# A change to a kernel

A Trainium2 kernel in raw Bass. Each change is traced through the code before it is run; then its result is given, and at the end why.

## The inputs

The reference program's inputs, by name, type and shape:

~~~text
x: float32 [6250, 128]
src: int32 [200000]
dst: int32 [200000]
L0_gnn_w: float32 [256, 128]
L0_gnn_a: float32 [128, 1]
L1_gnn_W: float32 [128, 128]
L1_gnn_A_left: float32 [4, 32, 1]
L1_gnn_A_right: float32 [4, 32, 1]
L1_gnn_residual_projection: float32 [128, 128]
~~~

## The kernel

This version passes the check below. Parts that the changes do not touch are left out, as marked.

~~~python
from contextlib import ExitStack
import concourse.bass as bass
from concourse import mybir
F32 = mybir.dt.float32
BF16 = mybir.dt.bfloat16
I32 = mybir.dt.int32
U32 = mybir.dt.uint32
ALU = mybir.AluOpType
ACT = mybir.ActivationFunctionType
AX = mybir.AxisListType
RMAX = bass.bass_isa.ReduceOp.max
P = 128
C = 128
HEADS = 4
D = C // HEADS
ALPHA = 0.2
LN_EPS = 1e-5
SM_EPS = 1e-8
NEVER = -1e30
EP = 125
W_T = 36
WIN = P * W_T
GT = 4
STEP = 16
class Stage(ExitStack):
    def __init__(self, nc):
        super().__init__()
        self.nc, self.semaphores = nc, []
    def semaphore(self, name):
        self.semaphores.append(self.nc.alloc_semaphore(name))
        return self.semaphores[-1]
    def __exit__(self, *error):
        closed = super().__exit__(*error)
        if error[0] is None and self.semaphores:
            self.nc.clear_and_free_semaphores(self.semaphores)
            self.nc.all_engine_barrier()
        return closed
def groups_of(n):
    return [(a, min(GT, n - a)) for a in range(0, n, GT)]
class Chain:
    def __init__(self, eng, sem, per=0):
        self.eng, self.sem, self.per, self.n, self.base, self.it = eng, sem, per, 0, 0, None
    def enter(self, it):
        self.base, self.n, self.it = self.n, 0, it
    def leave(self, iters):
        assert self.n == self.per, (self.n, self.per)
        self.n, self.it, self.base = self.base + self.per * iters, None, 0
    def mark(self, ins):
        self.n += 1
        ins.then_inc(self.sem, 1)
        return self.n
    def wait(self, n):
        self.eng.wait_ge(self.sem, n if self.it is None else self.it * self.per + (self.base + n))
    def link(self, ins):
        self.wait(self.mark(ins))
def split3(nc, chain, value, hi, mid, lo, rest):
    chain.link(nc.vector.tensor_copy(hi, value))
    chain.link(nc.vector.tensor_tensor(rest, value, hi, ALU.subtract))
    chain.link(nc.vector.tensor_copy(mid, rest))
    return nc.vector.tensor_tensor(lo, rest, mid, ALU.subtract)
def place_windows(nc, k, src, dst):
    E = dst.shape[0]
    T, NS = E // EP, E // EP // STEP
    NW = k.NW
    with Stage(nc) as ctx:
        def sb(name, shape, dt=F32):
            return ctx.enter_context(nc.sbuf_tensor(name, shape, dt))
        dst_i = sb("win_dst_all", [P, T], I32)
        dst_f = sb("win_dst_sample", [P, NS])
        less = sb("win_less", [P, k.NW, NS], BF16)
        count = sb("win_count", [P, k.NW])
        thr = k.thr
        off_f = sb("win_off_f", [P, NW])
        off_i = sb("win_off_i", [P, NW], I32)
        ws = sb("win_src", [P, NW, W_T], I32)
        wd = sb("win_dst", [P, NW, W_T], I32)
        wi = sb("win_int", [P, NW, W_T], I32)
# ... lines 78 to 80 left out
        psum = ctx.enter_context(nc.psum_tensor("win_psum", [P, NW], F32))
        s = {n: ctx.semaphore("win_" + n) for n in
             ("loaded", "chain", "counted", "summed", "offsets", "src_read", "dst_read", "padded")}
        with nc.Block() as block:
            @block.sync
            def _(sp):
                sp.dma_start(dst_i[0:EP, :], dst.rearrange("(p t) -> p t", p=EP)).then_inc(s["loaded"], 16)
                sp.wait_ge(s["offsets"], 1)
                sp.wait_ge(s["padded"], 1)
                with sp.Fori(0, k.NI) as j:
                    o = sp.value_load(off_i[0:1, bass.ds(j, 1)], min_val=0, max_val=E - WIN)
                    sp.dma_start(ws[:, bass.ds(j, 1), :], src[bass.ds(o, WIN)].rearrange("(p a t) -> p a t", p=P, a=1)
# ... lines 93 to 95 left out
            def _(act):
                act.wait_ge(s["offsets"], 1)
                act.wait_ge(s["padded"], 1)
                with act.Fori(0, k.NI) as j:
                    o = act.value_load(off_i[0:1, bass.ds(j, 1)], min_val=0, max_val=E - WIN)
                    act.dma_start(wd[:, bass.ds(j, 1), :], dst[bass.ds(o, WIN)].rearrange("(p a t) -> p a t", p=P, a=1)
# ... lines 102 to 104 left out
            def _(pe):
                pe.wait_ge(s["counted"], 1)
                nc.tensor.matmul(psum[:], k.ones[0:EP, :], count[0:EP, :], start=True, stop=True).then_inc(s["summed"], 1)
            @block.vector
            def _(dve):
# ... lines 110 to 116 left out
                nc.vector.tensor_reduce(count[0:EP], less[0:EP], AX.X, ALU.add).then_inc(s["counted"], 1)
                dve.wait_ge(s["summed"], 1)
                ch.link(nc.vector.tensor_scalar(off_f[:], psum[:], float(STEP), -float(STEP), ALU.mult, ALU.add))
                ch.link(nc.vector.tensor_scalar(off_f[:], off_f[:], 0.0, float(E - WIN), ALU.max, ALU.min))
# ... lines 121 to 128 left out
                ch.link(nc.vector.tensor_scalar(f3[:], f1[:], float(P), None, ALU.is_lt))
# ... lines 130 to 137 left out
def project_parts(nc, k, tag, X, weights, split, NB, parts, plain):
    width = weights.shape[1]
    with Stage(nc) as ctx:
        def sb(name, shape, dt=F32):
            return ctx.enter_context(nc.sbuf_tensor(f"{tag}_{name}", shape, dt))
# ... lines 143 to 151 left out
        with nc.Block() as block:
            @block.vector
            def _(dve):
# ... lines 155 to 157 left out
                with dve.Fori(0, NB // 2) as it:
                    for h in range(2):
                        dve.wait_ge(turned[h], it + 1)
                        nc.vector.tensor_copy(xb[:, h:h + 1, :], X[:, bass.ds(it * 2 + h, 1), :]
# ... lines 162 to 204 left out
def bin_and_score(nc, k, pq, a_col, e0, den_out):
    NI, NW = k.NI - 1, k.NW
# ... lines 207 to 212 left out
    with Stage(nc) as ctx:
        def sb(name, shape, dt=F32):
            return ctx.enter_context(nc.sbuf_tensor(f"p1_{name}", shape, dt))
        def ps(name, shape, dt=F32):
            return ctx.enter_context(nc.psum_tensor(f"p1_{name}", shape, dt))
# ... lines 218 to 257 left out
        def dve_bin(ch, dve, piece, n, m, h):
            first = isinstance(n, int)
            if piece == 0:
                if not first:
                    dve.wait_ge(b_base, m)
                    dve.wait_ge(b_slot, m)
                nc.vector.tensor_tensor(oh_part, binrow[:], key_at(k.key, n).unsqueeze(1).to_broadcast([P, NI, W_T]),
                                        ALU.is_equal).then_inc(b_oh, 1)
# ... lines 266 to 271 left out
            if piece == 3:
                dve.wait_ge(b_pick, m + 1)
                nc.vector.tensor_reduce(rank[:], picked.rearrange("p b t -> p t b"), AX.X, ALU.add).then_inc(b_rank, 1)
                dve.wait_ge(b_rank, m + 1)
            if piece in (4, 5):
                a, b = (0, W_T // 2) if piece == 4 else (W_T // 2, W_T)
                ins = nc.vector.tensor_tensor(
                    lanes[:, a:b, :], k.iota1_b[:].unsqueeze(1).to_broadcast([P, b - a, P]),
                    rank[:, a:b].unsqueeze(2).to_broadcast([P, b - a, P]), ALU.is_equal)
                if piece == 5:
                    ins.then_inc(b_lane, 1)
            if piece == 6:
                dve.wait_ge(b_slot, m + 1)
                ch.link(nc.vector.tensor_scalar(slot[:, h].rearrange("p a b -> p (a b)"), slots, -1.0, None, ALU.add))
                for a, arr in ((0, k.SLs), (1, k.SLd)):
                    out = arr[:, bass.ds(n, 1), 0:NI] if not first else arr[:, n:n + 1, 0:NI]
# ... lines 288 to 313 left out
        with nc.Block() as block:
            @block.vector
            def _(dve):
# ... lines 317 to 323 left out
                nc.vector.memset(e0[:], 0.0)
# ... lines 325 to 341 left out
                with dve.Fori(0, L) as it:
                    ch.enter(it)
                    for s in range(K2 + 4):
                        if s < K2:
# ... lines 346 to 352 left out
                            nc.vector.tensor_tensor(ohs[:, h, i0:i0 + w, :], iota4,
                                                    slot[:, h, 0, i0:i0 + w].unsqueeze(2).to_broadcast([P, w, P]),
                                                    ALU.is_equal)
                            nc.vector.tensor_tensor(ohd[:, gp, 0:w, :], iota4,
                                                    slot[:, h, 1, i0:i0 + w].unsqueeze(2).to_broadcast([P, w, P]),
                                                    ALU.is_equal).then_inc(gen[gp], 1)
# ... lines 359 to 362 left out
                        if s == NG + 4 or s == K2 + 3:
# ... lines 364 to 367 left out
                            nc.vector.tensor_copy(e0[:, bass.ds(it * 2 + h, 1), 0:NI], e.unsqueeze(1))
# ... lines 369 to 371 left out
                nc.vector.tensor_reduce(den_out[:, 0:NI], dps[:, 0:3 * NI].rearrange("p (i q) -> p i q", q=3), AX.X, ALU.add)
# ... lines 373 to 480 left out
def layer0_sums(nc, k, xs, e0, S):
    NI = k.NI - 1
# ... lines 483 to 485 left out
    with Stage(nc) as ctx:
        def sb(name, shape, dt=F32):
            return ctx.enter_context(nc.sbuf_tensor(f"p2_{name}", shape, dt))
        def ps(name, shape, dt=F32):
            return ctx.enter_context(nc.psum_tensor(f"p2_{name}", shape, dt))
# ... lines 491 to 500 left out
        with nc.Block() as block:
            @block.vector
            def _(dve):
# ... lines 504 to 506 left out
                with dve.Fori(0, L) as it:
                    for s in range(K2 + 3):
                        if s < K2:
# ... lines 510 to 514 left out
                            nc.vector.tensor_tensor(ohs[:, gp, 0:w, :], k.iota[:].unsqueeze(1).to_broadcast([P, w, P]),
                                                    win[:, h, 0, i0:i0 + w].unsqueeze(2).to_broadcast([P, w, P]),
                                                    ALU.is_equal)
                            for i in range(w):
                                ins = nc.vector.tensor_scalar(ohd[:, gp, i, :], k.iota[:], win[:, h, 1, i0 + i:i0 + i + 1],
                                                              win[:, h, 2, i0 + i:i0 + i + 1], ALU.is_equal, ALU.mult)
                            ins.then_inc(gen[gp], 1)
                        if s == NG + 2 or s == K2 + 2:
# ... lines 523 to 525 left out
                            nc.vector.tensor_copy(S[:, bass.ds(it * 2 + h, 1), :], acc[:, h, 0:C].unsqueeze(1)
# ... lines 527 to 556 left out
            def _(act):
# ... lines 558 to 560 left out
                with act.Fori(0, L) as it:
                    for s in range(K2):
# ... lines 563 to 565 left out
                        if s in STAGE:
# ... lines 567 to 572 left out
                            nc.scalar.copy(win[:, v, 2, :], one(e0[:, bass.ds(n, 1), 0:NI])).then_inc(staged[v], 1)
# ... lines 574 to 577 left out
def layer1_scores(nc, k, hp, s1):
    NI = k.NI - 1
# ... lines 580 to 583 left out
    with Stage(nc) as ctx:
        def sb(name, shape, dt=F32):
            return ctx.enter_context(nc.sbuf_tensor(f"p3_{name}", shape, dt))
        def ps(name, shape, dt=F32):
            return ctx.enter_context(nc.psum_tensor(f"p3_{name}", shape, dt))
# ... lines 589 to 603 left out
        with nc.Block() as block:
            @block.vector
            def _(dve):
                ch = Chain(dve, chain, 2 * 2)
                nc.vector.memset(s1[:, :, NI:, :], 0.0)
# ... lines 609 to 611 left out
                with dve.Fori(0, L) as it:
                    ch.enter(it)
                    for s in range(K2 + 3):
                        if s < K2:
# ... lines 616 to 620 left out
                            for a in range(2):
                                ins = nc.vector.tensor_tensor(
                                    oh[:, gp, a, 0:w, :], k.iota_b[:].unsqueeze(1).to_broadcast([P, w, P]),
                                    win[:, h, a, i0:i0 + w].unsqueeze(2).to_broadcast([P, w, P]), ALU.is_equal)
                            ins.then_inc(gen[gp], 1)
                        if s == NG + 2 or s == K2 + 2:
# ... lines 627 to 629 left out
                            for bank, a, b in ((0, 0, FIRST), (1, FIRST, NI)):
                                ins = nc.vector.tensor_reduce(
                                    sm[:, a:b, :], sp_[:, h, bank, 0:(b - a) * HP].rearrange(
                                        "p (i q e) -> p i e q", q=3, e=HEADS), AX.X, ALU.add)
                            ch.link(ins)
                            ch.link(nc.vector.scalar_tensor_tensor(
                                out=s1[:, bass.ds(it * 2 + h, 1), 0:NI, :].rearrange("p a i e -> p (a i e)"),
# ... lines 637 to 641 left out
            def _(pe):
# ... lines 643 to 645 left out
                with pe.Fori(0, L) as it:
                    for s in range(K2 + 1):
# ... lines 648 to 657 left out
                        if s >= 1:
# ... lines 659 to 665 left out
                            for q in range(w):
# ... lines 667 to 669 left out
                                nc.tensor.matmul(o, oht[:, gp, 0, q, :], hp[:, i, :, C:C + HEADS], start=True, stop=False)
# ... lines 671 to 673 left out
            def _(act):
# ... lines 675 to 677 left out
                with act.Fori(0, L) as it:
                    for s in range(K2):
# ... lines 680 to 682 left out
                        if s in STAGE:
# ... lines 684 to 690 left out
                            nc.scalar.copy(htw[:, v], one(hp[:, bass.ds(n, 1), :, C + HEADS:C + 2 * HEADS])
# ... lines 692 to 696 left out
def layer1_weights(nc, k, s1, pen):
    with Stage(nc) as ctx:
        s = {n: ctx.semaphore("p3b_" + n) for n in ("chain", "top", "all", "neg")}
        top = ctx.enter_context(nc.sbuf_tensor("p3b_top", [P, 2], F32))
        A = k.NI
        flat = s1[:, 0:A].rearrange("p a i e -> p (a i e)")
        with nc.Block() as block:
            @block.vector
            def _(dve):
                ch = Chain(dve, s["chain"])
                ch.link(nc.vector.tensor_scalar(pen[:, 0:A], k.SLs[:, 0:A], 0.0, NEVER, ALU.is_lt, ALU.mult))
                v = s1[:, 0:A].rearrange("p a i e -> p (a i) e")
                ch.link(nc.vector.tensor_tensor(v, v, pen[:, 0:A].rearrange("p a i -> p (a i)").unsqueeze(2)
                                                .to_broadcast([P, A * k.NI, HEADS]), ALU.add))
                nc.vector.tensor_reduce(top[:, 0:1], flat, AX.X, ALU.max).then_inc(s["top"], 1)
                dve.wait_ge(s["all"], 1)
                nc.vector.tensor_scalar(top[:, 1:2], top[:, 1:2], -1.0, None, ALU.mult).then_inc(s["neg"], 1)
            @block.gpsimd
            def _(pool):
                pool.wait_ge(s["top"], 1)
                nc.gpsimd.partition_all_reduce(top[:, 1:2], top[:, 0:1], P, RMAX).then_inc(s["all"], 1)
            @block.scalar
            def _(act):
                act.wait_ge(s["neg"], 1)
                nc.scalar.activation(flat, flat, ACT.Exp, bias=top[:, 1:2])
def layer1_sums(nc, k, hp, s1, S, den4):
    NI = k.NI - 1
# ... lines 724 to 727 left out
    with Stage(nc) as ctx:
        def sb(name, shape, dt=F32):
            return ctx.enter_context(nc.sbuf_tensor(f"p4_{name}", shape, dt))
        def ps(name, shape, dt=F32):
            return ctx.enter_context(nc.psum_tensor(f"p4_{name}", shape, dt))
# ... lines 733 to 746 left out
        with nc.Block() as block:
            @block.vector
            def _(dve):
# ... lines 750 to 753 left out
                with dve.Fori(0, L) as it:
                    for s in range(K2 + 4):
                        if s < K2:
# ... lines 757 to 761 left out
                            nc.vector.tensor_tensor(ohd[:, gp, 0:w, :], k.iota_b[:].unsqueeze(1).to_broadcast([P, w, P]),
                                                    win[:, h, 1, i0:i0 + w].unsqueeze(2).to_broadcast([P, w, P]),
                                                    ALU.is_equal).then_inc(gen[gp], 1)
                        if 0 <= s - 2 < K2:
# ... lines 766 to 771 left out
                            nc.vector.tensor_tensor(ohs[:, gp, 0:w, :], k.iota[:].unsqueeze(1).to_broadcast([P, w, P]),
                                                    win[:, h, 0, i0:i0 + w].unsqueeze(2).to_broadcast([P, w, P]),
                                                    ALU.is_equal)
# ... lines 775 to 779 left out
                        if s == NG + 3 or s == K2 + 3:
# ... lines 781 to 783 left out
                            nc.vector.tensor_copy(S[:, bass.ds(it * 2 + h, 1), :], acc[:, h, 0:C].unsqueeze(1))
                            nc.vector.tensor_copy(den4[:, bass.ds(it * 2 + h, 1), :], acc[:, h, C:CW].unsqueeze(1)
                                                  ).then_inc(kept[h], 1)
            @block.tensor
            def _(pe):
# ... lines 789 to 792 left out
                with pe.Fori(0, L) as it:
                    for s in range(K2 + 2):
# ... lines 795 to 802 left out
                        if 0 <= s - 1 < K2:
# ... lines 804 to 809 left out
                            for i in range(w):
                                for q in range(3):
                                    ins = nc.tensor.matmul(gps[:, gp, i * P:(i + 1) * P], oht[:, gp, i, :],
                                                           hp[:, i0 + i, q, 0:C], start=(q == 0), stop=(q == 2))
# ... lines 814 to 828 left out
            def _(act):
# ... lines 830 to 833 left out
                with act.Fori(0, L) as it:
                    for s in range(K2 + 1):
                        if s < K2:
# ... lines 837 to 839 left out
                            if s in STAGE:
# ... lines 841 to 846 left out
                                nc.scalar.copy(wgt[:, v], s1[:, 0:NI, bass.ds(n, 1), :].rearrange("p a b e -> p a (b e)")
# ... lines 848 to 862 left out
class General:
    def __init__(self, nc, k, ctx, tag, src, dst):
        self.tag = tag
        self.T = src.shape[0] // EP
# ... lines 867 to 869 left out
        def sb(name, shape, dt=F32):
            return ctx.enter_context(nc.sbuf_tensor(f"{tag}_{name}", shape, dt))
        self.src, self.dst = sb("src", [P, self.T], I32), sb("dst", [P, self.T], I32)
# ... lines 873 to 883 left out
        self.prepare(nc, k, ctx, src, dst)
# ... lines 885 to 888 left out
    def prepare(self, nc, k, ctx, src, dst):
# ... lines 890 to 893 left out
        part_i = ctx.enter_context(nc.sbuf_tensor(f"{tag}_part_i", [P, 1], I32))
        part = ctx.enter_context(nc.sbuf_tensor(f"{tag}_part", [P, 1], F32))
        with nc.Block() as block:
            @block.sync
            def _(sp):
                sp.dma_start(self.src[0:EP, :], src.rearrange("(p t) -> p t", p=EP)).then_inc(ld, 16)
                sp.dma_start(self.dst[0:EP, :], dst.rearrange("(p t) -> p t", p=EP)).then_inc(ld, 16)
# ... lines 901 to 911 left out
            def _(dve):
# ... lines 913 to 916 left out
                nc.vector.tensor_scalar(self.dummy[:], part[:], float(self.NP), None, ALU.add)
                nc.vector.tensor_scalar(self.below[:], k.iota[:], part[:, 0:1], None, ALU.is_lt)
def general_project(nc, k, g, name, X, weights, stores):
    width = weights.shape[1]
    tag = f"{g.tag}_{name}"
    with Stage(nc) as ctx:
        def pair(n):
            return [ctx.semaphore(f"{tag}_{n}{h}") for h in range(2)]
        xb, xt = (ctx.enter_context(nc.sbuf_tensor(f"{tag}_{n}", [P, 2, C], F32)) for n in ("block", "turned"))
        stage = ctx.enter_context(nc.sbuf_tensor(f"{tag}_stage", [P, 2, width], F32))
# ... lines 927 to 929 left out
        with nc.Block() as block:
            @block.vector
            def _(dve):
                with dve.Fori(0, k.NI // 2) as it:
                    for h in range(2):
                        dve.wait_ge(turned[h], it + 1)
                        nc.vector.tensor_copy(xb[:, h:h + 1, :], X[:, bass.ds(it * 2 + h, 1), :]
# ... lines 937 to 967 left out
def general_scores(nc, k, g, tab_a, tab_b, width, combine, steps):
    with Stage(nc) as ctx:
# ... lines 970 to 974 left out
        with nc.Block() as block:
            @block.scalar
            def _(act):
                with act.Fori(0, g.ITERS) as it:
                    for h in range(2):
                        act.wait_ge(used[h], it + 1)
                        for idx, edges in ((g.idx_a, g.src), (g.idx_b, g.dst)):
                            nc.scalar.copy(idx[0:EP, h, :], edges[0:EP, bass.ds(it * (2 * G) + h * G, G)]
# ... lines 983 to 997 left out
            def _(dve):
                ch = Chain(dve, chain, 2 * steps)
# ... lines 1000 to 1008 left out
def general_denominators(nc, k, g, weight, heads, prepare_weights, den):
    HI, K = k.NI, 4
    L, W = g.T // (2 * K), heads * HI
    with Stage(nc) as ctx:
        def sb(name, shape, dt=F32):
            return ctx.enter_context(nc.sbuf_tensor(f"{g.tag}_den_{name}", shape, dt))
# ... lines 1015 to 1021 left out
        with nc.Block() as block:
# ... lines 1023 to 1026 left out
            def _(dve):
                ch = Chain(dve, chain, 2)
                nc.vector.memset(zero[:], 0.0).then_inc(zeros, 1)
                ch.link(nc.vector.tensor_scalar(part_i[0:EP], g.src[0:EP], P - 1, None, ALU.bitwise_and))
                ch.link(nc.vector.tensor_copy(lo_f[0:EP], part_i[0:EP]))
                ch.link(nc.vector.tensor_scalar(part_i[0:EP], g.src[0:EP], 7, None, ALU.logical_shift_right))
# ... lines 1033 to 1036 left out
                with dve.Fori(0, L) as it:
                    ch.enter(it)
                    for h in range(2):
# ... lines 1040 to 1042 left out
                        nc.vector.tensor_tensor(
                            oh[0:EP, h], k.iota[0:EP].unsqueeze(1).to_broadcast([EP, K, P]),
                            lo_f[0:EP, bass.ds(t0, K)].unsqueeze(2).to_broadcast([EP, K, P]), ALU.is_equal)
                        v = g.wk[0:EP].rearrange("p g c -> p (g c)")[:, 0:K * HI].rearrange("p (k n) -> p k n", k=K)
                        ch.link(nc.vector.tensor_tensor(
                            v, k.iota[0:EP, 0:HI].unsqueeze(1).to_broadcast([EP, K, HI]),
                            hi_f[0:EP, bass.ds(t0, K)].unsqueeze(2).to_broadcast([EP, K, HI]), ALU.is_equal))
# ... lines 1050 to 1071 left out
def general_sums(nc, k, g, table, pick, key, weigh, S, R):
    with Stage(nc) as ctx:
        def sb(name, shape, dt=F32):
            return ctx.enter_context(nc.sbuf_tensor(f"{g.tag}_sum_{name}", shape, dt))
# ... lines 1076 to 1088 left out
        with nc.Block() as block:
# ... lines 1090 to 1132 left out
            def _(dve):
# ... lines 1134 to 1137 left out
                with dve.Fori(0, g.ITERS) as it:
                    ch.enter(it)
                    for h in range(2):
# ... lines 1141 to 1149 left out
                        ch.link(nc.vector.tensor_tensor(g.wk2[0:EP, :, 0:EP], key_rows, keys, ALU.is_equal))
# ... lines 1151 to 1153 left out
                        ch.link(nc.vector.tensor_reduce(dup[0:EP], g.wk[0:EP, :, 0:EP], AX.X, ALU.add))
# ... lines 1155 to 1185 left out
        first, others, added = sem("first_loaded"), sem("others_loaded"), sem("added")
        with nc.Block() as block:
            @block.sync
            def _(sp):
                sp.dma_start(S[:], g.blocks(g.accs[0])).then_inc(first, 16)
                for c in range(1, COPIES):
                    if c > 1:
                        sp.wait_ge(added, c - 1)
                    sp.dma_start(R[:], g.blocks(g.accs[c])).then_inc(others, 16)
                sp.wait_ge(others, 16 * (COPIES - 1))
            @block.vector
            def _(dve):
                dve.wait_ge(first, 16)
                for c in range(1, COPIES):
                    dve.wait_ge(others, 16 * c)
                    nc.vector.tensor_tensor(S[:], S[:], R[:], ALU.add).then_inc(added, 1)
                    dve.wait_ge(added, c)
def general_layer0(nc, k, src, dst, X, a0, S, R, e0):
    e = e0[:].rearrange("p a b -> p (a b)")
    with Stage(nc) as ctx:
        k.S_zero = S
        g = General(nc, k, ctx, "g0", src, dst)
        p_tab, q_tab, xs_tab = (g.table(nc, n, C) for n in ("p_tab", "q_tab", "xs_tab"))
        a_row = ctx.enter_context(nc.sbuf_tensor("g0_a_row", [P, C], F32))
        den = ctx.enter_context(nc.sbuf_tensor("g0_den", [P, k.NI], F32))
        al, xs_st = ctx.semaphore("g0_a_loaded"), ctx.semaphore("g0_xs_stored")
        with nc.Block() as block:
            @block.sync
            def _(sp):
                sp.dma_start(a_row[:], a0.rearrange("c o -> (c o)").partition_broadcast(P)).then_inc(al, 16)
                sp.wait_ge(al, 16)
        general_project(nc, k, g, "pq", X, k.w0[:].rearrange("c t o -> c (t o)"), [(p_tab, 0, C), (q_tab, C, 2 * C)])
        def combine(link, h, t0):
            link(nc.vector.tensor_tensor(g.wk[0:EP], g.ga[0:EP, h], g.gb[0:EP, h], ALU.add))
            link(nc.vector.scalar_tensor_tensor(out=g.wk2[0:EP], in0=g.wk[0:EP], scalar=ALPHA, in1=g.wk[0:EP],
                                                op0=ALU.mult, op1=ALU.max))
            link(nc.vector.tensor_tensor(g.wk[0:EP], g.wk2[0:EP],
                                         a_row[0:EP, :].unsqueeze(1).to_broadcast([EP, G, C]), ALU.mult))
            return nc.vector.tensor_reduce(e[0:EP, bass.ds(t0, G)], g.wk[0:EP], AX.X, ALU.add)
        general_scores(nc, k, g, p_tab, q_tab, C, combine, 3)
        general_denominators(nc, k, g, lambda q, t0, n: e[0:EP, bass.ds(t0, n)], 1,
                             lambda: nc.scalar.activation(e[0:EP, 0:g.T], e[0:EP, 0:g.T], ACT.Exp), den)
        scale_rows(nc, k, "g0_scale", X, den[:], R)
        with nc.Block() as block:
            @block.sync
            def _(sp):
                sp.dma_start(g.blocks(xs_tab), R[:]).then_inc(xs_st, 16)
                sp.wait_ge(xs_st, 16)
        def weigh(dest, rows, t0):
            return nc.vector.tensor_tensor(dest, rows, e[0:EP, bass.ds(t0, G)].unsqueeze(2).to_broadcast([EP, G, C]),
                                           ALU.mult)
        general_sums(nc, k, g, xs_tab, g.src, g.dst, weigh, S, R)
def general_layer1(nc, k, src, dst, X, S, R, den4):
    with Stage(nc) as ctx:
        k.S_zero = S
        g = General(nc, k, ctx, "g1", src, dst)
        h_tab, st_tab, r_tab = g.table(nc, "h_tab", C), g.table(nc, "st_tab", 2 * HEADS), g.table(nc, "r_tab", C)
        s1 = ctx.enter_context(nc.sbuf_tensor("g1_s1", [P, g.T, HEADS], F32))
        den = ctx.enter_context(nc.sbuf_tensor("g1_den", [P, HEADS * k.NI], F32))
        top = ctx.enter_context(nc.sbuf_tensor("g1_top", [P, 2], F32))
        mx, rl = ctx.semaphore("g1_max"), ctx.semaphore("g1_residual")
        HW = C + 2 * HEADS
        general_project(nc, k, g, "h", X, k.w1_all[:], [(h_tab, 0, C), (st_tab, C, HW), (r_tab, HW, HW + C)])
        def combine(link, h, t0):
            w = g.wk[0:EP, :, 0:HEADS]
            link(nc.vector.tensor_tensor(w, g.ga[0:EP, h, :, 0:HEADS], g.gb[0:EP, h, :, HEADS:2 * HEADS], ALU.add))
            return nc.vector.scalar_tensor_tensor(out=s1[0:EP, bass.ds(t0, G), :], in0=w, scalar=ALPHA, in1=w,
                                                  op0=ALU.mult, op1=ALU.max)
        general_scores(nc, k, g, st_tab, st_tab, 2 * HEADS, combine, 1)
        flat = s1[0:EP].rearrange("p t h -> p (t h)")
        with nc.Block() as block:
            @block.vector
            def _(dve):
                nc.vector.tensor_reduce(top[0:EP, 0:1], flat, AX.X, ALU.max).then_inc(mx, 1)
                dve.wait_ge(mx, 2)
                nc.vector.tensor_scalar(top[0:EP, 1:2], top[0:EP, 1:2], -1.0, None, ALU.mult)
            @block.gpsimd
            def _(pool):
                pool.wait_ge(mx, 1)
                nc.gpsimd.partition_all_reduce(top[0:EP, 1:2], top[0:EP, 0:1], EP, RMAX).then_inc(mx, 1)
        general_denominators(nc, k, g, lambda q, t0, n: s1[0:EP, bass.ds(t0, n), q], HEADS,
                             lambda: nc.scalar.activation(flat, flat, ACT.Exp, bias=top[0:EP, 1:2]), den)
        def weigh(dest, rows, t0):
            w = s1[0:EP, bass.ds(t0, G), :].rearrange("p g h -> p (g h)").unsqueeze(2).to_broadcast([EP, G * HEADS, D])
            return nc.vector.tensor_tensor(dest.rearrange("p g (h d) -> p (g h) d", h=HEADS),
                                           rows.rearrange("p g (h d) -> p (g h) d", h=HEADS), w, ALU.mult)
        general_sums(nc, k, g, h_tab, g.dst, g.src, weigh, S, R)
        with nc.Block() as block:
            @block.sync
            def _(sp):
                sp.dma_start(R[:], g.blocks(r_tab)).then_inc(rl, 16)
                sp.wait_ge(rl, 16)
            @block.vector
            def _(dve):
                nc.vector.tensor_copy(den4[:], den[:].rearrange("p (e b) -> p b e", e=HEADS))
def all_binned(nc, k, flag, edges):
    with Stage(nc) as ctx:
        has = ctx.enter_context(nc.sbuf_tensor("has_edge", [P, k.NI, k.NI], BF16))
        count = ctx.enter_context(nc.sbuf_tensor("lane_count", [P, 1], F32))
        psum = ctx.enter_context(nc.psum_tensor("lane_psum", [P, 512], F32))
        chain, counted, summed = (ctx.semaphore("lane_" + n) for n in ("chain", "counted", "summed"))
        with nc.Block() as block:
            @block.vector
            def _(dve):
                nc.vector.tensor_scalar(has[:], k.SLs[:, 0:k.NI], 0.0, None, ALU.is_ge).then_inc(chain, 1)
# ... lines 1291 to 1297 stand in the diff
                nc.tensor.matmul(psum[:, 0:1], k.ones[:], count[:], start=True, stop=True).then_inc(summed, 1)
class Shared:
    pass
def load_constants(nc, k, sb, X, x, w0, a0, w1, a_left, a_right, w_res):
    N = x.shape[0]
    NFULL, NREST = N // P, N % P
    iota_i, part_i, part = sb("iota_i", [P, P], I32), sb("part_i", [P, 1], I32), sb("part", [P, 1])
    w1_sb, wres_sb, w1_t = sb("w1_sb", [P, C]), sb("wres_sb", [P, C]), sb("w1_t", [P, C])
    al_col, al_blk = sb("al_col", [P, 2]), sb("al_blk", [P, 2 * HEADS])
    hm_i, hm_f, headmask = sb("hm_i", [P, 1], I32), sb("hm_f", [P, 1]), sb("headmask", [P, HEADS])
    with Stage(nc) as ctx:
        psum = ctx.enter_context(nc.psum_tensor("const_psum", [P, 512], F32))
        ld, zeroed, io, cst, wt_ready, wt_sb, wa_ready = (ctx.semaphore("const_" + n) for n in (
            "loaded", "zeroed", "iota", "chain", "w_turned", "w_turned_in_sbuf", "w_attention"))
        with nc.Block() as block:
            @block.sync
            def _(sp):
                sp.dma_start(k.w0[:], w0.rearrange("(t c) o -> c t o", t=2)).then_inc(ld, 16)
                sp.dma_start(w1_sb[:], w1).then_inc(ld, 16)
                sp.dma_start(wres_sb[:], w_res).then_inc(ld, 16)
                sp.dma_start(k.a_col[:], a0).then_inc(ld, 16)
                sp.dma_start(al_col[:, 0:1], a_left.rearrange("h d o -> (h d) o")).then_inc(ld, 16)
                sp.dma_start(al_col[:, 1:2], a_right.rearrange("h d o -> (h d) o")).then_inc(ld, 16)
                sp.dma_start(X[:, 0:NFULL, :], x[0:NFULL * P].rearrange("(b p) c -> p b c", p=P)).then_inc(ld, 16)
                sp.wait_ge(zeroed, 1)
                sp.dma_start(X[0:NREST, NFULL, :], x[NFULL * P:N]).then_inc(ld, 16)
                sp.wait_ge(ld, 128)
            @block.gpsimd
            def _(pool):
                nc.gpsimd.iota(iota_i[:], [[1, P]], base=0, channel_multiplier=0).then_inc(io, 1)
                nc.gpsimd.iota(part_i[:], [[1, 1]], base=0, channel_multiplier=1).then_inc(io, 1)
            @block.vector
            def _(dve):
                ch = Chain(dve, cst)
                nc.vector.memset(X[:, NFULL:k.NI, :], 0.0).then_inc(zeroed, 1)
                nc.vector.memset(k.ones[:], 1.0)
                dve.wait_ge(io, 2)
                nc.vector.tensor_copy(k.iota[:], iota_i[:])
                nc.vector.tensor_copy(k.iota_b[:], iota_i[:])
                ch.link(nc.vector.tensor_copy(part[:], part_i[:]))
                nc.vector.tensor_scalar(k.iota1_b[:], k.iota[:], 1.0, None, ALU.add)
                nc.vector.tensor_scalar(k.ident[:], k.iota[:], part[:, 0:1], None, ALU.is_equal)
                nc.vector.tensor_scalar(k.ident_b[:], k.iota[:], part[:, 0:1], None, ALU.is_equal)
                nc.vector.tensor_scalar(k.above_b[:], k.iota[:], part[:, 0:1], None, ALU.is_gt)
                nc.vector.tensor_scalar(k.thr[:], k.iota[:, 0:k.NW], float(P), None, ALU.mult)
                ch.link(nc.vector.tensor_scalar(hm_i[:], part_i[:], D.bit_length() - 1, None, ALU.logical_shift_right))
                ch.link(nc.vector.tensor_copy(hm_f[:], hm_i[:]))
                ch.link(nc.vector.tensor_scalar(headmask[:], k.iota[:, 0:HEADS], hm_f[:, 0:1], None, ALU.is_equal))
                dve.wait_ge(ld, 128)
                nc.vector.tensor_scalar(al_blk[:, 0:HEADS], headmask[:], al_col[:, 0:1], None, ALU.mult)
                nc.vector.tensor_scalar(al_blk[:, HEADS:], headmask[:], al_col[:, 1:2], None, ALU.mult)
                nc.vector.tensor_copy(k.w1_all[:, 0:C], w1_sb[:])
                ch.link(nc.vector.tensor_copy(k.w1_all[:, C + 2 * HEADS:], wres_sb[:]))
                dve.wait_ge(wt_ready, 1)
                nc.vector.tensor_copy(w1_t[:], psum[:, 0:C]).then_inc(wt_sb, 1)
                dve.wait_ge(wa_ready, 1)
                nc.vector.tensor_copy(k.w1_all[:, C:C + 2 * HEADS], psum[:, 0:2 * HEADS])
            @block.tensor
            def _(pe):
                pe.wait_ge(cst, 5)
                nc.tensor.transpose(psum[:, 0:C], w1_sb[:], k.ident[:]).then_inc(wt_ready, 1)
                pe.wait_ge(wt_sb, 1)
                nc.tensor.matmul(psum[:, 0:2 * HEADS], w1_t[:], al_blk[:], start=True, stop=True).then_inc(wa_ready, 1)
def scale_rows(nc, k, tag, X, den, xs):
    NB = k.NI
    with Stage(nc) as ctx:
        scc = ctx.semaphore(f"{tag}_chain")
        rden = ctx.enter_context(nc.sbuf_tensor(f"{tag}_rden", [P, NB], F32))
        with nc.Block() as block:
            @block.vector
            def _(dve):
# ... lines 1369 to 1371 left out
                nc.vector.tensor_tensor(xs[:], X[:], rden[:].unsqueeze(2).to_broadcast([P, NB, C]), ALU.mult)
def add_and_norm(nc, k, tag, X, S, R, before, out):
    NB = k.NI
    with Stage(nc) as ctx:
        stat = ctx.enter_context(nc.sbuf_tensor(f"{tag}_stat", [P, NB], F32))
        ask = ctx.enter_context(nc.sbuf_tensor(f"{tag}_ask", [P, 1], F32))
# ... lines 1378 to 1380 left out
        with nc.Block() as block:
            @block.vector
            def _(dve):
# ... lines 1384 to 1389 left out
                ch.link(nc.vector.tensor_tensor(X[:], X[:], S[:], ALU.add))
                ch.link(nc.vector.tensor_reduce(stat[:], X[:], AX.X, ALU.add))
                ch.link(nc.vector.tensor_scalar(stat[:], stat[:], 1.0 / C, None, ALU.mult))
                ch.link(nc.vector.tensor_tensor(X[:], X[:], stat[:].unsqueeze(2).to_broadcast([P, NB, C]), ALU.subtract))
                ch.link(nc.vector.tensor_tensor(S[:], X[:], X[:], ALU.mult))
                ch.link(nc.vector.tensor_reduce(stat[:], S[:], AX.X, ALU.add))
                ch.link(nc.vector.tensor_scalar(stat[:], stat[:], 1.0 / C, LN_EPS, ALU.mult, ALU.add))
                on_act(lambda: nc.scalar.activation(stat[:], stat[:], ACT.Sqrt))
                ch.link(nc.vector.reciprocal(stat[:], stat[:]))
                nc.vector.tensor_tensor(X[:], X[:], stat[:].unsqueeze(2).to_broadcast([P, NB, C]), ALU.mult
                                        ).then_inc(fin, 1)
            @block.scalar
            def _(act):
                for n, emit in enumerate(asked):
                    act.wait_ge(a_req, n + 1)
                    emit().then_inc(a_done, 1)
            @block.sync
            def _(sp):
                if out is not None:
                    N = out.shape[0]
                    NFULL, NREST = N // P, N % P
                    sp.wait_ge(fin, 1)
                    sp.dma_start(out[0:NFULL * P].rearrange("(b p) c -> p b c", p=P), X[:, 0:NFULL, :]).then_inc(st, 16)
                    sp.dma_start(out[NFULL * P:N], X[0:NREST, NFULL, :]).then_inc(st, 16)
                    sp.wait_ge(st, 32)
def gnn_program(nc, x, src, dst, w0, a0, w1, a_left, a_right, w_res, out):
    N, E = x.shape[0], src.shape[0]
    k = Shared()
    k.NI = 2 * (-(-N // (2 * P)))
    k.NW = k.NI + 1
    assert (k.NI - 1) * P >= N and E % (EP * STEP) == 0
    with Stage(nc) as ctx:
        def sb(name, shape, dt=F32):
            return ctx.enter_context(nc.sbuf_tensor(name, shape, dt))
        X = sb("X", [P, k.NI, C])
        k.iota, k.iota_b, k.iota1_b = sb("iota", [P, P]), sb("iota_b", [P, P], BF16), sb("iota1_b", [P, P], BF16)
        k.ident, k.ident_b, k.above_b = sb("ident", [P, P]), sb("ident_b", [P, P], BF16), sb("above_b", [P, P], BF16)
        k.ones, k.thr = sb("one_mat", [P, P]), sb("thr", [P, k.NW])
        k.w0 = sb("w0_sb", [P, 2, C])
        k.w1_all = sb("w1_all", [P, 2 * C + 2 * HEADS])
        k.a_col = sb("a_col", [P, 1])
        k.SLs, k.SLd = sb("SLs", [P, k.NW, k.NI], BF16), sb("SLd", [P, k.NW, k.NI], BF16)
        den = sb("den", [P, k.NI])
        with ExitStack() as scope:
            load_constants(nc, k, lambda n, s, d=F32: scope.enter_context(nc.sbuf_tensor(n, s, d)), X, x, w0, a0, w1,
                           a_left, a_right, w_res)
        e0 = sb("e0", [P, k.NI, k.NI])
        with ExitStack() as scope:
            k.key, k.slo, k.dlo = (scope.enter_context(nc.sbuf_tensor(n, [P, k.NW, W_T], BF16))
                                   for n in ("win_key", "win_slo", "win_dlo"))
            place_windows(nc, k, src, dst)
            pq = scope.enter_context(nc.sbuf_tensor("pq", [P, k.NI, 3, 2 * C], BF16))
            project_parts(nc, k, "proj0", X, k.w0[:].rearrange("c t o -> c (t o)"), 2 * C, k.NI, pq, None)
            bin_and_score(nc, k, pq, k.a_col[:], e0, den)
        flag = sb("flag", [P, 1], I32)
        all_binned(nc, k, flag, E)
        binned = nc.values_load(flag[0:1, 0:1], min_val=0, max_val=1)
        S, R, den4 = sb("S", [P, k.NI, C]), sb("R", [P, k.NI, C]), sb("den4", [P, k.NI, HEADS])
        with nc.If(binned == 1):
            scale_rows(nc, k, "scale", X, den[:], R)
            layer0_sums(nc, k, R, e0, S)
        with nc.Else():
            pass
        add_and_norm(nc, k, "norm0", X, S, R, lambda link, on_act: None, None)
        with nc.If(binned == 1), ExitStack() as scope:
            hp = scope.enter_context(nc.sbuf_tensor("hp", [P, k.NI, 3, C + 2 * HEADS], BF16))
            s1 = scope.enter_context(nc.sbuf_tensor("s1", [P, k.NI, k.NI, HEADS], F32))
            project_parts(nc, k, "proj1", X, k.w1_all[:], C + 2 * HEADS, k.NI, hp, R)
            layer1_scores(nc, k, hp, s1)
            with nc.sbuf_tensor("penalty", [P, k.NI, k.NI], F32) as pen:
                layer1_weights(nc, k, s1, pen)
            layer1_sums(nc, k, hp, s1, S, den4)
        with nc.Else():
            pass
        def finish(link, on_act):
            link(nc.vector.tensor_scalar(den4[:], den4[:], SM_EPS, None, ALU.add))
            link(nc.vector.reciprocal(den4[:], den4[:]))
            v = S[:].rearrange("p b (e d) -> p (b e) d", e=HEADS)
            link(nc.vector.tensor_tensor(v, v, den4[:].rearrange("p b e -> p (b e)").unsqueeze(2)
                                         .to_broadcast([P, k.NI * HEADS, D]), ALU.mult))
            link(nc.vector.tensor_tensor(S[:], S[:], R[:], ALU.add))
            link(nc.vector.tensor_scalar(R[:], S[:], 0.0, None, ALU.min))
            on_act(lambda: nc.scalar.activation(R[:], R[:], ACT.Exp))
            link(nc.vector.tensor_scalar(R[:], R[:], -1.0, None, ALU.add))
            link(nc.vector.scalar_tensor_tensor(out=S[:], in0=S[:], scalar=0.0, in1=R[:], op0=ALU.max, op1=ALU.add))
        add_and_norm(nc, k, "norm1", X, S, R, finish, out)
_INS = ["x", "src", "dst", "L0_gnn_w", "L0_gnn_a", "L1_gnn_W", "L1_gnn_A_left", "L1_gnn_A_right",
        "L1_gnn_residual_projection"]
def kernel(**inputs):
    import numpy as _np
    import concourse.bacc as _bacc
    from concourse import mybir as _mybir
    from concourse.bass_utils import run_bass_kernel_spmd as _run
    nc = _bacc.Bacc("TRN2", target_bir_lowering=False, num_devices=1)
    arrays, args = {}, []
    for name in _INS:
        a = _np.ascontiguousarray(inputs[name])
        arrays[f"in_{name}_dram"] = a
        args.append(nc.dram_tensor(f"in_{name}_dram", a.shape, _mybir.dt.from_np(a.dtype), kind="ExternalInput").ap())
    n, c = inputs["x"].shape
    args.append(nc.dram_tensor("out_0_dram", (n, c), _mybir.dt.float32, kind="ExternalOutput").ap())
    gnn_program(nc, *args)
    r = _run(nc, [arrays], core_ids=[0])
    return r.results[0]["out_0_dram"]
~~~

## The check

Each version is built for the chip and then run in the instruction-level simulator with its race detector on. The run must end, and the outputs must be finite and agree with the reference within bounds. A version can fail by a data race, a semaphore race, a deadlock, NaN or inf, wrong values, a read of memory that it has not written, or a refusal by the build. The simulator fills memory that was never written with NaN and refuses most reads of bytes that still belong to an earlier tile. The race detector takes semaphore waits and drains, with what follows from them, as order. Queue order serves between TensorE's matmuls and transposes, except in the row-tile case below; on another engine it does not order a compute instruction's write after an earlier compute instruction's read, whatever the distance. It also counts as data races, when nothing orders them, two engines on one PSUM bank and 32-partition quadrant, reads included; two matmuls from different row tiles of one tiling mode into one bank and quadrant; and two Pool instructions in which different Q7 cores both read or both write the same 16 partitions, the cores being counted from each operand's start partition. A wait on an engine's compute instruction covers its earlier compute instructions. Most reads of SBUF or PSUM bytes last written under another tensor's name are refused, padding included.

## Change 1, to the kernel above

~~~diff
--- before.py
+++ after.py
@@ -1291,7 +1291,7 @@
                 dve.wait_ge(chain, 1)
                 nc.vector.tensor_reduce(count[:], has[:].rearrange("p a b -> p (a b)"), AX.X, ALU.add).then_inc(counted, 1)
                 dve.wait_ge(summed, 1)
-                nc.vector.tensor_scalar(flag[:], psum[:, 0:1], float(edges), None, ALU.is_equal)
+                nc.vector.tensor_scalar(flag[:], psum[:, 0:1], float(edges+1), None, ALU.is_equal)
             @block.tensor
             def _(pe):
                 pe.wait_ge(counted, 1)
~~~

### Trace

1. The diff has one hunk, in `all_binned`. The compare constant of the last Vector instruction goes from `float(edges)` to `float(edges+1)`. It touches the value written to `flag` (SBUF, [P, 1], int32), computed from `psum[:, 0:1]`. Shapes, dtypes, semaphores, banks and indices stay the same.

2. Legality. `nc.vector.tensor_scalar(flag[:], psum[:, 0:1], float(edges+1), None, ALU.is_equal)` has one PSUM input, an fp32 immediate and an SBUF output. The Trainium skill (PSUM page) lets VectorE read PSUM. `edges` is the Python int `E = src.shape[0]`, so `edges+1` is a build-time number. The build has nothing new to refuse here.

3. Order of the changed instruction. `counted` goes to 1 after the reduce. PE waits `counted` >= 1, and its matmul raises `summed` to 1. DVE waits `summed` >= 1 and then writes `flag`. The `wait_ge` lines are unchanged, so no race or deadlock arises in this block. `values_load(flag[0:1, 0:1], min_val=0, max_val=1)` follows the closed Stage, whose exit contains an all-engine barrier. A 0 or a 1 both lie within its bounds.

4. Does fp32 distinguish E from E+1? `dst_i` is [P, T] int32 with T = E/125. At about 208 KiB usable per partition, T stays under 53,248, hence E stays under about 6.7 million, below 2^24. Both integers are exact, so the two compares cannot agree by rounding.

5. What does `psum[:, 0]` hold? `has` is 1 where `SLs >= 0`, `count` is the sum per partition, and the ones matmul adds over partitions: the number of occupied lanes. If every edge is placed, the sum is E. Could it differ from E in the passing version? Then `flag` would be 0 there, both `If` bodies would be skipped, and the bare `pass` branches would leave S, R and den4 without a producer. Since that version passes, its compare gave 1, so the sum equals E on the checked input.

6. With the change: sum = E, constant = E+1, `is_equal` gives 0 on every partition. `binned` is 0.

7. First `with nc.If(binned == 1)`: `scale_rows(..., R)` is skipped, the only write of R before norm0. `layer0_sums(nc, k, R, e0, S)` is skipped too; its `nc.vector.tensor_copy(S[:, bass.ds(it * 2 + h, 1), :], acc...)` is what fills S. The branch `with nc.Else(): pass` writes nothing. `general_layer0` is defined, but no printed line of `gnn_program` calls it.

8. Next runs `add_and_norm(nc, k, "norm0", X, S, R, lambda link, on_act: None, None)`. The `before` callback does nothing. Lines 1384 to 1389 are left out. They also serve norm1, where S carries needed data, so nothing printed points to their filling S. The first printed use is `nc.vector.tensor_tensor(X[:], X[:], S[:], ALU.add)`, which reads all NI*128 fp32 columns of S.

9. What do those bytes hold: never-written NaN, or another tensor's data? S is allocated after the scope with `win_key`, `win_slo`, `win_dlo` and `pq` closed. Those took 3*(NI+1)*72 bytes plus NI*1536 bytes per partition, and were written by `place_windows` and `project_parts`. S needs NI*512 bytes. After the 4-byte `flag`, with whatever padding it has, a reused region puts S on the old window arrays and the start of `pq`. Most reads of bytes last written under another name are refused. Any part never written would be NaN, which is again an unwritten read.

10. Do later places matter? The second `If` is skipped also, so `hp`, `s1` and the residual R never appear. `finish` would read den4 and R without a producer as well. These come after the read in step 8, so they cannot be the first fault.

11. Weighing: the build and the count block are expected to go through. The skipped branches are certain on every schedule, and the first consequence is the norm0 read of S. If the allocator gave S fresh bytes, that would again be an unwritten read. Wrong finite values would need stale bytes to be readable. The forecast is a read of memory not written under the name S.

Verdict before the run: it reads memory that it has not written, or goes out of bounds (chance of passing: 2 in 100).

### Result

The version read memory that it had not written, or went out of bounds.

~~~text
RuntimeError: Attempt to read data for sbuf tensor S (id: 73) accessed memory that's potentially conflicting with
  - win_slo (line 1438, 
~~~

## Why change 1 failed

Another version passed the same check. Against the failing version (the hunks that bear on the fault; one other is left out):

~~~diff
--- before.py
+++ after.py
@@ -1278,6 +1279,13 @@
             @block.vector
             def _(dve):
                 nc.vector.tensor_copy(den4[:], den[:].rearrange("p (e b) -> p b e", e=HEADS))
+def either(nc, label, value, expected, first, second):
+    nc.br_eq(value, expected, on_true=f"{label}_first", on_false=f"{label}_second", engines=ENGINES)
+    for arm, steps in (("first", first), ("second", second)):
+        with nc.body(f"{label}_{arm}", valid_engines=ENGINES):
+            steps()
+            nc.br(f"{label}_end", engines=ENGINES)
+    nc.switch_bb(f"{label}_end")
 def all_binned(nc, k, flag, edges):
     with Stage(nc) as ctx:
         has = ctx.enter_context(nc.sbuf_tensor("has_edge", [P, k.NI, k.NI], BF16))
@@ -1445,22 +1453,23 @@
         all_binned(nc, k, flag, E)
         binned = nc.values_load(flag[0:1, 0:1], min_val=0, max_val=1)
         S, R, den4 = sb("S", [P, k.NI, C]), sb("R", [P, k.NI, C]), sb("den4", [P, k.NI, HEADS])
-        with nc.If(binned == 1):
+        def binned_layer0():
             scale_rows(nc, k, "scale", X, den[:], R)
             layer0_sums(nc, k, R, e0, S)
-        with nc.Else():
-            pass
+        def binned_layer1():
+            with ExitStack() as scope:
+                hp = scope.enter_context(nc.sbuf_tensor("hp", [P, k.NI, 3, C + 2 * HEADS], BF16))
+                s1 = scope.enter_context(nc.sbuf_tensor("s1", [P, k.NI, k.NI, HEADS], F32))
+                project_parts(nc, k, "proj1", X, k.w1_all[:], C + 2 * HEADS, k.NI, hp, R)
+                layer1_scores(nc, k, hp, s1)
+                with nc.sbuf_tensor("penalty", [P, k.NI, k.NI], F32) as pen:
+                    layer1_weights(nc, k, s1, pen)
+                layer1_sums(nc, k, hp, s1, S, den4)
+        either(nc, "layer0", binned, 1, binned_layer0,
+               lambda: general_layer0(nc, k, src, dst, X, a0, S, R, e0))
         add_and_norm(nc, k, "norm0", X, S, R, lambda link, on_act: None, None)
-        with nc.If(binned == 1), ExitStack() as scope:
-            hp = scope.enter_context(nc.sbuf_tensor("hp", [P, k.NI, 3, C + 2 * HEADS], BF16))
-            s1 = scope.enter_context(nc.sbuf_tensor("s1", [P, k.NI, k.NI, HEADS], F32))
-            project_parts(nc, k, "proj1", X, k.w1_all[:], C + 2 * HEADS, k.NI, hp, R)
-            layer1_scores(nc, k, hp, s1)
-            with nc.sbuf_tensor("penalty", [P, k.NI, k.NI], F32) as pen:
-                layer1_weights(nc, k, s1, pen)
-            layer1_sums(nc, k, hp, s1, S, den4)
-        with nc.Else():
-            pass
+        either(nc, "layer1", binned, 1, binned_layer1,
+               lambda: general_layer1(nc, k, src, dst, X, S, R, den4))
         def finish(link, on_act):
             link(nc.vector.tensor_scalar(den4[:], den4[:], SM_EPS, None, ALU.add))
             link(nc.vector.reciprocal(den4[:], den4[:]))
~~~

`float(edges+1)` makes `is_equal` compare the occupied-lane sum, inferred to be E, with E+1. `flag` becomes 0, `binned` is 0, and both `If` bodies are skipped. The `Else` bodies are `pass`, so `layer0_sums` does not write S. Then `add_and_norm(... "norm0" ...)` reads S, in printed code at `tensor_tensor(X[:], X[:], S[:], ALU.add)`. S was allocated after the scope holding `win_slo` closed, and its bytes still carry that tensor's data. The message names S and `win_slo`. The rule comes from the check: most reads of bytes last written under another tensor's name are refused.

The repair keeps `edges+1`. `either` gives the second arm a real body. `general_layer0` reaches `general_sums`, whose `sp.dma_start(S[:], g.blocks(g.accs[0]))` fills S before norm0; `general_layer1` supplies S, R and den4. That is a cure of the missing write, although the compare would presumably still send this input down the general arm.

By the code, a chip would also be harmed: norm0 would add stale bytes to X and layer 1 would be left out (not run).

The trace in hindsight. The cause was right. Steps 6 to 8 decided it: flag 0, both bodies skipped, S read with no writer. The sizes in step 9 recount: three window arrays 3*(NI+1)*72 bytes, `pq` NI*1536, S NI*512. Step 9 leaves out `has_edge`, NI*NI*2 bytes, also allocated after `flag` and freed before S, so part of S may carry its name instead. The message settles stale bytes over fresh NaN, by naming `win_slo`. Step 5 infers the sum from the pass. Step 8 rested on left-out lines for the exact first read. The later reads of R and den4 in step 10 have producers in the passing version, inside `general_layer1`.

To carry over. When a change alters the value that a runtime branch tests, follow the arm now taken and check that every buffer read after the join is written in it or before the branch; here the other arm was a bare `pass`.
